# A change to a kernel

A Trainium2 kernel in Tile for eight cores. Each change is traced through the code before it is run; then its result is given, and at the end why.

## The inputs

From the reference program:

~~~python
kernel_name = 'mk_xattn_seq_d1_seqx_r8_48d724'
~~~

The reference program's inputs, by name, type and shape, before any split over the cores:

~~~text
x: bfloat16 [8, 256, 128]
ctx_768: bfloat16 [8, 1601, 96]
L0_xattn_wq1: bfloat16 [128, 1024]
L0_xattn_wk1: bfloat16 [128, 1024]
L0_xattn_wv1: bfloat16 [128, 1024]
L0_xattn_wo1: bfloat16 [1024, 128]
L0_xattn_bo1: bfloat16 [128]
L0_xattn_g1: bfloat16 [128]
L0_xattn_b1: bfloat16 [128]
L0_xattn_wq2: bfloat16 [128, 1024]
L0_xattn_wk2: bfloat16 [96, 1024]
L0_xattn_wv2: bfloat16 [96, 1024]
L0_xattn_wo2: bfloat16 [1024, 128]
L0_xattn_bo2: bfloat16 [128]
L0_xattn_g2: bfloat16 [128]
L0_xattn_b2: bfloat16 [128]
L0_xattn_w_ff1: bfloat16 [128, 1024]
L0_xattn_b_ff1: bfloat16 [1024]
L0_xattn_w_ff2: bfloat16 [512, 128]
L0_xattn_b_ff2: bfloat16 [128]
L0_xattn_g3: bfloat16 [128]
L0_xattn_b3: bfloat16 [128]
~~~

## The kernel

This version passes the check below.

~~~python
from concourse import bass, mybir
BF = mybir.dt.bfloat16
F32 = mybir.dt.float32
I32 = mybir.dt.int32
ACTF = mybir.ActivationFunctionType
OP = mybir.AluOpType
AX = mybir.AxisListType
ET = mybir.EngineType
ALL = ("core_a", "core_b", "hbm")
def input_shard_spec():
    return {"x": (ALL, None, None), "ctx_768": (ALL, None, None)}
def kernel(tc, ins, outs):
    nc = tc.nc
    out = outs[0]
    W = {k[len("L0_xattn_"):]: v for k, v in ins.items() if k.startswith("L0_xattn_")}
    x_d = ins["x"][0, :, :]
    c_d = ins["ctx_768"][0, :, :]
    with (
        tc.sbuf_pool(name="const", bufs=1) as cp,
        tc.sbuf_pool(name="work", bufs=3) as wp,
    ):
        def ct(shape, dt, name):
            return cp.tile(shape, dt, name=name)
        x_sb = ct([128, 2, 128], BF, "x_sb")
        vt1 = ct([2, 128], BF, "vt1")
        vt = ct([128, 128], BF, "vt")
        ident = ct([128, 128], BF, "ident")
        zw = ct([128, 512], BF, "zw")
        wq1 = ct([128, 1024], BF, "wq1")
        wk1 = ct([128, 1024], BF, "wk1")
        wv1 = ct([128, 1024], BF, "wv1")
        wv2 = ct([96, 1024], BF, "wv2")
        wo1 = ct([128, 8, 128], BF, "wo1")
        wo2 = ct([128, 8, 128], BF, "wo2")
        wf1 = ct([128, 1024], BF, "wf1")
        wf2 = ct([128, 4, 128], BF, "wf2")
        cst = ct([128, 13, 96], BF, "cst")
        ones = ct([128, 1], F32, "ones")
        neg_half = ct([128, 2], F32, "neg_half")
        vcol1 = ct([128, 2], F32, "vcol1")
        vcol = ct([128, 15], F32, "vcol")
        rall = ct([128, 2, 2, 16], F32, "rall")
        hT = ct([128, 256], BF, "hT")
        qT1 = ct([128, 2, 8, 128], BF, "qT1")
        kT1 = ct([128, 8, 256], BF, "kT1")
        v1 = ct([128, 2, 16, 65], BF, "v1")
        condT = ct([96, 13, 124], BF, "condT")
        wqT = ct([128, 8, 128], BF, "wqT")
        wkT = ct([128, 8, 96], BF, "wkT")
        A = ct([128, 16, 96], BF, "A")
        V2 = ct([128, 13, 16, 65], BF, "V2")
        x1 = ct([128, 2, 128], F32, "x1")
        x2 = ct([128, 2, 128], F32, "x2")
        h2T = ct([128, 2, 128], BF, "h2T")
        h3T = ct([128, 2, 128], BF, "h3T")
        QT = ct([96, 2, 16, 128], BF, "QT")
        oT = ct([128, 2, 8, 128], BF, "oT")
        y = ct([128, 2, 128], BF, "y")
        every = ct([128, 8, 256], BF, "every")
        on_s = [ct([128, 1024], BF, f"on_s{t}") for t in range(2)]
        on_x = [ct([128, 1024], BF, f"on_x{t}") for t in range(2)]
        gg0 = ct([128, 512], F32, "gg0")
        as0 = ct([128, 512], F32, "as0")
        ge0 = ct([128, 512], F32, "ge0")
        ge1 = ct([128, 512], F32, "ge1")
        Av = A[:].rearrange("p (a b) c -> p a b c", b=2)
        nc.sync.dma_start(out=x_sb[:], in_=x_d.rearrange("(p t) d -> p t d", t=2))
        h0, h1 = slice(0, 512), slice(512, 1024)
        nc.sync.dma_start(out=wq1[:, h0], in_=W["wq1"][:, h0])
        nc.sync.dma_start(out=wk1[:, h0], in_=W["wk1"][:, h0])
        nc.sync.dma_start(out=vt1[0:1, :], in_=W["g1"][:].unsqueeze(0))
        nc.sync.dma_start(out=vt1[1:2, :], in_=W["b1"][:].unsqueeze(0))
        nc.sync.dma_start(out=cst[0:123, :, :], in_=c_d[0:1599, :].rearrange("(p c) d -> p c d", c=13))
        nc.sync.dma_start(out=cst[123:124, 0:2, :], in_=c_d[1599:1601, :].unsqueeze(0))
        nc.sync.dma_start(out=wq1[:, h1], in_=W["wq1"][:, h1])
        nc.sync.dma_start(out=wk1[:, h1], in_=W["wk1"][:, h1])
        nc.sync.dma_start(out=wv1[:], in_=W["wv1"][:, :])
        nc.sync.dma_start_transpose(out=wkT[:], in_=W["wk2"][:, :])
        nc.sync.dma_start_transpose(out=wqT[:], in_=W["wq2"][:, :])
        nc.sync.dma_start(out=wo1[:], in_=W["wo1"][:, :].rearrange("(c p) d -> p c d", p=128))
        nc.sync.dma_start(out=wv2[:], in_=W["wv2"][:, :])
        nc.sync.dma_start(out=wo2[:], in_=W["wo2"][:, :].rearrange("(c p) d -> p c d", p=128))
        nc.sync.dma_start(out=wf1[:], in_=W["w_ff1"][:, :])
        nc.sync.dma_start(out=wf2[:], in_=W["w_ff2"][:, :].rearrange("(c p) d -> p c d", p=128))
        nc.vector.memset(zw[:], 0.0)
        nc.gpsimd.memset(neg_half[:], -0.5)
        nc.gpsimd.memset(ident[:], 0.0)
        nc.gpsimd.affine_select(out=ident[:], in_=ident[:], compare_op=OP.not_equal, fill=1.0,
                                base=0, pattern=[[-1, 128]], channel_multiplier=1)
        nc.vector.memset(vt[:], 0.0)
        nc.gpsimd.memset(condT[:, 2:13, 123:124], 0.0)
        nc.gpsimd.memset(v1[:, :, :, 64:65], 1.0)
        nc.gpsimd.memset(ones[:], 1.0)
        def sel(r):
            return ident[:, r:r + 1].to_broadcast([128, 128])
        P = {}
        def tile_of(tag, shape, dt, name):
            return P[tag].tile(list(shape), dt, name=name, tag=tag)
        def acc(name, shape=(128, 512), dt=F32):
            return tile_of("acc", shape, dt, name)
        def misc(name, shape=(128, 512), dt=F32):
            return tile_of("misc", shape, dt, name)
        def sct(name, shape=(128, 2, 512), dt=F32):
            return tile_of("sc", shape, dt, name)
        def ccopy(eng, o, i):
            if eng == "a":
                nc.scalar.copy(o, i)
            else:
                nc.vector.tensor_copy(o, i)
        def ln_stats(src, mv):
            st = wp.tile([128, 6], F32, name="bnst")
            nc.vector.bn_stats(out=st[:], in_=src)
            nc.vector.bn_aggr(out=mv, in_=st[:])
        def ln_rstd(var, rs, n):
            ve = wp.tile([128, 2], F32, name="ve")
            nc.vector.tensor_scalar(out=ve[:, 0:n], in0=var, scalar1=1e-5, scalar2=None, op0=OP.add)
            nc.gpsimd.tensor_tensor(out=rs, in0=ve[:, 0:n], in1=neg_half[:, 0:n], op=OP.pow)
        def ln_norm(src, mean, rs):
            nrm = wp.tile([128, 128], BF, name="nrm")
            nc.vector.tensor_scalar(out=nrm[:], in0=src, scalar1=mean, scalar2=rs, op0=OP.subtract, op1=OP.mult)
            return nrm
        def ln_T(nrm, vc, hT_out, ptile, eng="v"):
            pt = ptile("pt", (128, 128), BF)
            nc.tensor.transpose(pt[:], nrm[:], ident[:])
            if eng == "a":
                nc.scalar.activation(hT_out, pt[:], ACTF.Identity, bias=vc[:, 1:2], scale=vc[:, 0:1])
                return
            nc.vector.tensor_scalar(out=hT_out, in0=pt[:], scalar1=vc[:, 0:1], scalar2=vc[:, 1:2],
                                    op0=OP.mult, op1=OP.add)
        def ln_a(src):
            mv = wp.tile([128, 2], F32, name="mv")
            rs = wp.tile([128, 1], F32, name="rs")
            ln_stats(src, mv[:])
            ln_rstd(mv[:, 1:2], rs[:], 1)
            return src, mv, rs
        def ln_b(st, vc, hT_out, ptile):
            src, mv, rs = st
            nrm = ln_norm(src, mv[:, 0:1], rs[:])
            ln_T(nrm, vc, hT_out, ptile)
        def cond_T(c0, n, eng, ptile):
            pc = ptile("pc", (96, 1024), BF)
            for i in range(n):
                rows = 124 if c0 + i < 2 else 123
                nc.tensor.transpose(pc[:, i * 124:i * 124 + rows], cst[0:rows, c0 + i, :], ident[0:rows, 0:rows])
            pcv = pc[:, 0:n * 124].rearrange("p (a b) -> p a b", b=124)
            if c0 < 2:
                ccopy(eng, condT[:, c0:2, :], pcv[:, 0:2 - c0, :])
            c1 = max(c0, 2)
            ccopy(eng, condT[:, c1:c0 + n, 0:123], pcv[:, c1 - c0:n, 0:123])
        v2_done = set()
        def v2_chunk(j, c, eng, ptile):
            pb = ptile("pv2")
            nc.tensor.matmul(pb[0:124, :], lhsT=condT[:, c, :], rhs=wv2[:, j * 512:(j + 1) * 512], start=True, stop=True)
            ccopy(eng, V2[0:124, c, 8 * j:8 * j + 8, 0:64], pb[0:124, :].rearrange("p (h d) -> p h d", d=64))
            v2_done.add((j, c))
        def a_build(p0, par, eng, ptile):
            pa = ptile("pa")
            for i in range(4):
                nc.tensor.matmul(pa[:, i * 96:(i + 1) * 96], lhsT=wqT[par * 64:(par + 1) * 64, p0 + i, :],
                                 rhs=wkT[par * 64:(par + 1) * 64, p0 + i, :], start=True, stop=True)
            ccopy(eng, Av[:, p0:p0 + 4, par, :], pa[:, 0:384].rearrange("p (a c) -> p a c", c=96))
        def k_proj(g, eng, ptile):
            pq = ptile("pk")
            for i in range(2):
                nc.tensor.matmul(pq[:, i * 256:(i + 1) * 256], lhsT=wk1[:, (2 * g + i) * 128:(2 * g + i + 1) * 128], rhs=hT[:], start=True, stop=True)
            ccopy(eng, kT1[:, 2 * g:2 * g + 2, :].rearrange("p a b -> p (a b)"), pq[:])
        def q_proj(t, j, eng, ptile):
            pq = ptile("pq")
            for i in range(4):
                nc.tensor.matmul(pq[:, i * 128:(i + 1) * 128], lhsT=wq1[:, (4 * j + i) * 128:(4 * j + i + 1) * 128],
                                 rhs=hT[:, t * 128:(t + 1) * 128], start=True, stop=True)
            ccopy(eng, qT1[:, t, 4 * j:4 * j + 4, :].rearrange("p a b -> p (a b)"), pq[:])
        def v1_proj(c, j, eng, ptile):
            pb = ptile("pv1")
            nc.tensor.matmul(pb[:], lhsT=hT[:, c * 128:(c + 1) * 128], rhs=wv1[:, j * 512:(j + 1) * 512], start=True, stop=True)
            ccopy(eng, v1[:, c, 8 * j:8 * j + 8, 0:64], pb[:].rearrange("p (h d) -> p h d", d=64))
        def self_scores(t, g, neg=None, warm=0):
            sc = sct("sc1")
            for _ in range(warm):
                nc.tensor.matmul(sc[:, 0, :], lhsT=zw[:, 0:128], rhs=zw[:], start=True, stop=True)
            scv = sc[:].rearrange("p b (c a q) -> p b c a q", c=2, a=2)
            for c in range(2):
                for i in range(2):
                    p = 2 * g + i
                    for par in range(2):
                        sl = slice(par * 64, par * 64 + 64)
                        nc.tensor.matmul(scv[:, par, c, i, :], lhsT=kT1[sl, p, c * 128:(c + 1) * 128],
                                         rhs=qT1[sl, t, p, :], start=True, stop=neg is None)
                        if neg is not None:
                            h = 2 * p + par
                            nc.tensor.matmul(scv[:, par, c, i, :], lhsT=neg["sel"][:, h:h + 1].to_broadcast([128, 128]),
                                             rhs=neg["mT"][:], start=False, stop=True)
            e1 = wp.tile([128, 2, 2, 2, 128], BF, name="e1", bufs=8)
            nc.scalar.activation(e1[:].rearrange("p a b c d -> p (a b c d)"), sc[:].rearrange("p a b -> p (a b)"), ACTF.Exp, scale=0.125)
            return e1
        def norm_out(ac, rr, on, g):
            acv = ac[:, 0:260].rearrange("p (h d) -> p h d", d=65)
            nc.vector.reciprocal(rr, acv[:, :, 64])
            nc.vector.tensor_tensor(out=on[:, g * 256:(g + 1) * 256].rearrange("p (h d) -> p h d", d=64), in0=acv[:, :, 0:64],
                                    in1=rr.unsqueeze(2).to_broadcast([128, 4, 64]), op=OP.mult)
        def self_pv(t, g, e1, on, ptile):
            ac = ptile("ac1")
            first = True
            for c in range(2):
                for i in range(2):
                    for par in range(2):
                        hh = 2 * i + par
                        nc.tensor.matmul(ac[:, hh * 65:(hh + 1) * 65], lhsT=e1[:, par, c, i, :], rhs=v1[:, c, 4 * g + hh, :],
                                         start=first, stop=(c == 1), skip_group_check=True)
                        first = False
            norm_out(ac, rall[:, 0, t, 4 * g:4 * g + 4], on, g)
        def o_T(on, t, i0, n, eng, ptile):
            po = ptile("po", (128, 1024), BF)
            for i in range(n):
                nc.tensor.transpose(po[:, i * 128:(i + 1) * 128], on[:, (i0 + i) * 128:(i0 + i + 1) * 128], ident[:])
            ccopy(eng, oT[:, t, i0:i0 + n, :].rearrange("p a b -> p (a b)"), po[:, 0:n * 128])
        def o_proj(ps, wo, t, i0, n, brow=None, xres=None):
            if brow is not None:
                nc.tensor.matmul(ps, lhsT=sel(brow), rhs=vt[:], start=True, stop=False)
            if xres is not None:
                nc.tensor.matmul(ps, lhsT=ident[:], rhs=xres, start=False, stop=False)
            for i in range(i0, i0 + n):
                nc.tensor.matmul(ps, lhsT=oT[:, t, i, :], rhs=wo[:, i, :], start=False, stop=(i == 7))
        def q2_proj(t, g, eng, ptile):
            pq = ptile("pq2")
            for i in range(4):
                nc.tensor.matmul(pq[0:96, i * 128:(i + 1) * 128], lhsT=A[:, 4 * g + i, :], rhs=h2T[:, t, :], start=True, stop=True)
            ccopy(eng, QT[:, t, 4 * g:4 * g + 4, :].rearrange("p a b -> p (a b)"), pq[0:96, :])
        def dummies(sc, n):
            for _ in range(n):
                nc.tensor.matmul(sc[:, 1, :], lhsT=zw[:, 0:128], rhs=zw[:], start=True, stop=True)
        def x_scores(items, neg=None, sc=None):
            if sc is None:
                sc = sct("sc2")
            for i, (t, g, c) in enumerate(items):
                nc.tensor.matmul(sc[0:124, i, :], lhsT=condT[:, c, :], rhs=QT[:, t, 4 * g:4 * g + 4, :],
                                 start=True, stop=neg is None, skip_group_check=neg is not None)
                if neg is not None:
                    for hh in range(4):
                        h = 4 * g + hh
                        nc.tensor.matmul(sc[0:124, i, hh * 128:(hh + 1) * 128], lhsT=neg["sel"][:, h:h + 1].to_broadcast([128, 124]),
                                         rhs=neg["mT"][:], start=False, stop=True, skip_group_check=True)
            return sc
        def x_exp(sc, items):
            n = len(items)
            e2 = wp.tile([128, 2, 4, 128], BF, name="e2", bufs=16)
            nc.scalar.activation(e2[0:124, 0:n].rearrange("p a b c -> p (a b c)"), sc[0:124, 0:n, :].rearrange("p a b -> p (a b)"), ACTF.Exp, scale=0.125)
            return e2
        acs = {}
        def x_pv(e2, i, item, on):
            t, g, c = item
            if c == 0:
                acs[t, g] = acc("ac2")
            ac = acs[t, g]
            kk = 124 if c < 2 else 123
            for hh in range(4):
                nc.tensor.matmul(ac[:, hh * 65:(hh + 1) * 65], lhsT=e2[0:kk, i, hh, :], rhs=V2[0:kk, c, 4 * g + hh, :],
                                 start=(c == 0 and hh == 0), stop=(c == 12), skip_group_check=True)
            if c == 12:
                norm_out(ac, rall[:, 1, t, 4 * g:4 * g + 4], on, g)
        def ff1_bias(k, ps):
            for i in range(4):
                nc.tensor.matmul(ps[:, i * 128:(i + 1) * 128], lhsT=vt[:], rhs=sel(4 + 4 * k + i),
                                 start=(i == 0), stop=False, skip_group_check=True)
        def ff1_main(t, k, ps):
            for i in range(4):
                f = 4 * k + i
                nc.tensor.matmul(ps[:, i * 128:(i + 1) * 128], lhsT=wf1[:, f * 128:(f + 1) * 128], rhs=h3T[:, t, :],
                                 start=False, stop=True, skip_group_check=True)
        def ff2(t, a_src, ge, po):
            u = wp.tile([128, 4, 128], BF, name="u")
            nc.tensor.matmul(po, lhsT=sel(14), rhs=vt[:], start=True, stop=False)
            for hf in range(2):
                fs = slice(256 * hf, 256 * hf + 256)
                nc.vector.tensor_tensor(out=u[:, 2 * hf:2 * hf + 2, :].rearrange("p a b -> p (a b)"), in0=a_src[:, fs], in1=ge[:, fs], op=OP.mult)
                for i in range(2 * hf, 2 * hf + 2):
                    nc.tensor.matmul(po, lhsT=u[:, i, :], rhs=wf2[:, i, :], start=False, stop=(i == 3))
            nc.vector.tensor_tensor(out=y[:, t, :], in0=po, in1=x2[:, t, :], op=OP.add)
        with (
            tc.manual_schedule(engines={ET.PE, ET.Activation, ET.DVE, ET.Pool}),
            tc.psum_pool(name="sc", bufs=2) as P["sc"],
            tc.psum_pool(name="acc", bufs=2) as P["acc"],
            tc.psum_pool(name="misc", bufs=2) as P["misc"],
        ):
            wt = sct("warm")
            for i in range(8):
                nc.tensor.matmul(wt[:, 0, :], lhsT=zw[:, 0:128], rhs=zw[:], start=True, stop=True)
            mv1 = ct([128, 2, 2], F32, "mv1")
            rs1 = ct([128, 2], F32, "rs1")
            for t in range(2):
                ln_stats(x_sb[:, t, :], mv1[:, t, :])
            ln_rstd(mv1[:, :, 1], rs1[:], 2)
            nrm1 = [ln_norm(x_sb[:, t, :], mv1[:, t, 0:1], rs1[:, t:t + 1]) for t in range(2)]
            nc.gpsimd.memset(V2[:, :, :, 64:65], 1.0)
            for i, n in enumerate(["g2", "b2", "bo1"]):
                r = {"g2": 0, "b2": 1, "bo1": 12}[n]
                nc.gpsimd.dma_start(out=vt[r:r + 1, :], in_=W[n][:].unsqueeze(0))
            nc.gpsimd.dma_start(out=vt[4:12, :], in_=W["b_ff1"][:].rearrange("(a b) -> a b", b=128))
            for r, n in ((2, "g3"), (3, "b3"), (13, "bo2"), (14, "b_ff2")):
                nc.gpsimd.dma_start(out=vt[r:r + 1, :], in_=W[n][:].unsqueeze(0))
            pv = misc("pv", (128, 128), BF)
            nc.tensor.transpose(pv[:, 0:2], vt1[:], ident[0:2, 0:2])
            nc.vector.tensor_copy(vcol1[:], pv[:, 0:2])
            ln_T(nrm1[0], vcol1, hT[:, 0:128], misc)
            ln_T(nrm1[1], vcol1, hT[:, 128:256], misc, "a")
            v2q = [(j, c) for j in range(2) for c in range(13)]
            def v2(eng, ptile=misc, n=1):
                for _ in range(n):
                    if v2q:
                        v2_chunk(*v2q.pop(0), eng, ptile)
            e = {}
            q_proj(0, 0, "a", acc)
            k_proj(0, "v", acc)
            q_proj(0, 1, "a", misc)
            k_proj(1, "v", misc)
            e[0, 0] = self_scores(0, 0)
            v1_proj(1, 1, "a", acc)
            k_proj(2, "v", acc)
            e[0, 1] = self_scores(0, 1)
            k_proj(3, "v", misc)
            v1_proj(0, 0, "v", misc)
            e[0, 2] = self_scores(0, 2)
            v1_proj(1, 0, "v", acc)
            v1_proj(0, 1, "v", acc)
            e[0, 3] = self_scores(0, 3)
            self_pv(0, 0, e[0, 0], on_s[0], misc)
            self_pv(0, 1, e[0, 1], on_s[0], misc)
            q_proj(1, 0, "a", acc)
            self_pv(0, 2, e[0, 2], on_s[0], acc)
            o_T(on_s[0], 0, 0, 4, "v", misc)
            e[1, 0] = self_scores(1, 0)
            self_pv(0, 3, e[0, 3], on_s[0], misc)
            ps1 = acc("ps1")
            o_proj(ps1[:, 0:128], wo1, 0, 0, 4, 12, x_sb[:, 0, :])
            o_T(on_s[0], 0, 4, 4, "v", misc)
            o_proj(ps1[:, 0:128], wo1, 0, 4, 4)
            st = ln_a(ps1[:, 0:128])
            e[1, 1] = self_scores(1, 1)
            a_build(0, 0, "v", misc)
            pvc = misc("pvc", (128, 128), BF)
            nc.tensor.transpose(pvc[:, 0:15], vt[0:15, :], ident[0:15, 0:15])
            nc.vector.tensor_copy(vcol[:], pvc[:, 0:15])
            q_proj(1, 1, "a", acc)
            a_build(0, 1, "a", misc)
            src, mv, rs = st
            nrm = ln_norm(src, mv[:, 0:1], rs[:])
            cond_T(0, 8, "v", misc)
            e[1, 2] = self_scores(1, 2)
            ln_T(nrm, vcol[:, 0:2], h2T[:, 0, :], acc)
            cond_T(8, 5, "a", misc)
            q2_proj(0, 0, "a", misc)
            a_build(4, 0, "v", misc)
            self_pv(1, 0, e[1, 0], on_s[1], acc)
            nc.vector.tensor_copy(x1[:, 0, :], ps1[:, 0:128])
            e[1, 3] = self_scores(1, 3)
            items = [(t, g, c) for t in range(2) for g in range(4) for c in range(13)]
            steps = [items[0:1]] + [items[i:i + 2] for i in range(1, 103, 2)] + [items[103:104]]
            scs = {}
            scs[0] = x_scores(steps[0])
            scs[1] = x_scores(steps[1])
            def a_oproj(t, wo, brow, xres, fin):
                ps = misc("psp")
                o_proj(ps[:, 0:128], wo, t, 0, 8, brow, xres)
                fin(ps[:, 0:128])
            def fin1(ps):
                nc.vector.tensor_copy(x1[:, 1, :], ps)
            def fin2(ps):
                nc.vector.tensor_tensor(out=x2[:, 0, :], in0=ps, in1=x1[:, 0, :], op=OP.add)
            lnst = {}
            def lna(key, src):
                lnst[key] = ln_a(src)
            def lnn(key):
                src, mv, rs = lnst[key]
                lnst[key] = ln_norm(src, mv[:, 0:1], rs[:])
            def lnt(key, vc, o):
                ln_T(lnst[key], vc, o, misc)
            def a_ff1(k, dst):
                ps = misc("pf")
                ff1_bias(k, ps)
                ff1_main(0, k, ps)
                nc.vector.tensor_copy(dst[:], ps[:])
            def L(f, *a):
                return lambda: f(*a)
            closed = {}
            def after(t, g):
                return lambda s: closed.get((t, g), 99) < s
            chains = [
                [(s, None, L(v2, "va"[s % 3 == 1])) for s in range(26)],
                [(0, None, L(a_build, 4, 1, "v", misc)), (1, None, L(q2_proj, 0, 1, "v", misc)),
                 (5, None, L(q2_proj, 0, 2, "v", misc)), (7, None, L(q2_proj, 0, 3, "v", misc))],
                [(2 * g, None, L(self_pv, 1, g, e[1, g], on_s[1], misc)) for g in range(1, 4)] + [
                    (9, None, L(o_T, on_s[1], 1, 0, 8, "v", misc)),
                    (11, None, L(a_oproj, 1, wo1, 12, x_sb[:, 1, :], fin1)),
                    (12, None, L(lna, "b2", x1[:, 1, :])),
                    (13, None, L(lnn, "b2")),
                    (15, None, L(lnt, "b2", vcol[:, 0:2], h2T[:, 1, :])),
                ] + [(16 + 2 * g, None, L(q2_proj, 1, g, "v", misc)) for g in range(4)],
                [(27, after(0, 3), L(o_T, on_x[0], 0, 0, 8, "v", misc)),
                 (29, None, L(a_oproj, 0, wo2, 13, None, fin2)),
                 (30, None, L(lna, "a3", x2[:, 0, :])),
                 (31, None, L(lnn, "a3")),
                 (33, None, L(lnt, "a3", vcol[:, 2:4], h3T[:, 0, :])),
                 (34, None, L(a_ff1, 1, gg0)),
                 (36, None, L(a_ff1, 0, as0))],
                [(33 + 7 * g, after(1, g), L(o_T, on_x[1], 1, 2 * g, 2, "v", misc)) for g in range(3)],
            ]
            pend = []
            v2_old = set(v2_done)
            nst = len(steps)
            for s in range(nst):
                e2 = x_exp(scs.pop(s), steps[s])
                if s + 2 < nst:
                    scs[s + 2] = x_scores(steps[s + 2])
                for i, it in enumerate(steps[s]):
                    pend.append((e2, i, it))
                n = 0
                while pend and n < 4 and (pend[0][2][1] // 2, pend[0][2][2]) in v2_old:
                    a = pend.pop(0)
                    x_pv(*a, on_x[a[2][0]])
                    if a[2][2] == 12:
                        closed[a[2][0], a[2][1]] = s
                    n += 1
                v2_old = set(v2_done)
                for ch in chains:
                    if ch and ch[0][0] <= s and (ch[0][1] is None or ch[0][1](s)):
                        ch.pop(0)[2]()
            assert not pend and not v2q and not any(chains)
            big_a = sct("tail_a")
            big_b = sct("tail_b")
            po = big_a[:, 0, 0:128]
            o_proj(po, wo2, 1, 0, 6, 13)
            ff1_bias(1, big_b[:, 0, :])
            ff1_bias(0, big_b[:, 1, :])
            nc.scalar.activation(ge0[:], gg0[:], ACTF.Gelu)
            o_T(on_x[1], 1, 6, 2, "v", misc)
            o_proj(po, wo2, 1, 6, 2)
            nc.vector.tensor_tensor(out=x2[:, 1, :], in0=po, in1=x1[:, 1, :], op=OP.add)
            st = ln_a(x2[:, 1, :])
            ln_b(st, vcol[:, 2:4], h3T[:, 1, :], acc)
            ff1_main(1, 1, big_b[:, 0, :])
            ff1_main(1, 0, big_b[:, 1, :])
            for hf in range(2):
                fs = slice(256 * hf, 256 * hf + 256)
                nc.scalar.activation(ge1[:, fs], big_b[:, 0, fs], ACTF.Gelu)
            pff = misc("pff")
            ff2(0, as0[:], ge0[:], pff[:, 0:128])
            pff = misc("pff")
            ff2(1, big_b[:, 1, :], ge1[:], pff[:, 0:128])
            yf = y[:].rearrange("p a b -> p (a b)")
            with tc.collective(replica_groups=[list(range(8))], shared_outs=[every[:]], sems=1) as cc:
                (recv,) = cc.sems
                cc.remote_dma_broadcast_einops(every[:], yf, remote_sem=recv, repeat="R p f -> S p R f")
                cc.wait_inc(recv, 16, acquire=[every[:]])
        nc.sync.dma_start(out=out[:, :, :].rearrange("r (p t) d -> p r (t d)", t=2), in_=every[:])
~~~

## The check

Each version is built for the chip and then run in the instruction-level simulator with its race detector on. The run must end, and the outputs must be finite and agree with the reference within bounds. A version can fail by a data race, a semaphore race, a deadlock, NaN or inf, wrong values, a read of memory that it has not written, or a refusal by the build. The simulator fills memory that was never written with NaN and refuses most reads of bytes that still belong to an earlier tile. Tile gives a tile its slot at its first write; tiles of one tag take their slots in the order in which the code first writes them, while other ready work may be reordered; a deadlock over slots is found when the kernel is built. The race detector takes semaphore waits and drains, with what follows from them, as order. Queue order serves between TensorE's matmuls and transposes, except in the row-tile case below; on another engine it does not order a compute instruction's write after an earlier compute instruction's read, whatever the distance. It also counts as data races, when nothing orders them, two engines on one PSUM bank and 32-partition quadrant, reads included; two matmuls from different row tiles of one tiling mode into one bank and quadrant; and two Pool instructions in which different Q7 cores both read or both write the same 16 partitions, the cores being counted from each operand's start partition. A wait on an engine's compute instruction covers its earlier compute instructions. Most reads of SBUF or PSUM bytes last written under another tensor's name are refused, padding included.

## Change 1, to the kernel above

~~~diff
--- before.py
+++ after.py
@@ -23,7 +23,8 @@
             return cp.tile(shape, dt, name=name)
         x_sb = ct([128, 2, 128], BF, "x_sb")
         vt1 = ct([2, 128], BF, "vt1")
-        vt = ct([128, 128], BF, "vt")
+        vta = ct([3, 128], BF, "vta")
+        vtb = ct([12, 128], BF, "vtb")
         ident = ct([128, 128], BF, "ident")
         zw = ct([128, 512], BF, "zw")
         wq1 = ct([128, 1024], BF, "wq1")
@@ -38,7 +39,8 @@
         ones = ct([128, 1], F32, "ones")
         neg_half = ct([128, 2], F32, "neg_half")
         vcol1 = ct([128, 2], F32, "vcol1")
-        vcol = ct([128, 15], F32, "vcol")
+        vcol2 = ct([128, 2], F32, "vcol2")
+        vcol3 = ct([128, 2], F32, "vcol3")
         rall = ct([128, 2, 2, 16], F32, "rall")
         hT = ct([128, 256], BF, "hT")
         qT1 = ct([128, 2, 8, 128], BF, "qT1")
@@ -70,11 +72,11 @@
         nc.sync.dma_start(out=wk1[:, h0], in_=W["wk1"][:, h0])
         nc.sync.dma_start(out=vt1[0:1, :], in_=W["g1"][:].unsqueeze(0))
         nc.sync.dma_start(out=vt1[1:2, :], in_=W["b1"][:].unsqueeze(0))
-        nc.sync.dma_start(out=cst[0:123, :, :], in_=c_d[0:1599, :].rearrange("(p c) d -> p c d", c=13))
-        nc.sync.dma_start(out=cst[123:124, 0:2, :], in_=c_d[1599:1601, :].unsqueeze(0))
         nc.sync.dma_start(out=wq1[:, h1], in_=W["wq1"][:, h1])
         nc.sync.dma_start(out=wk1[:, h1], in_=W["wk1"][:, h1])
         nc.sync.dma_start(out=wv1[:], in_=W["wv1"][:, :])
+        nc.sync.dma_start(out=cst[0:123, :, :], in_=c_d[0:1599, :].rearrange("(p c) d -> p c d", c=13))
+        nc.sync.dma_start(out=cst[123:124, 0:2, :], in_=c_d[1599:1601, :].unsqueeze(0))
         nc.sync.dma_start_transpose(out=wkT[:], in_=W["wk2"][:, :])
         nc.sync.dma_start_transpose(out=wqT[:], in_=W["wq2"][:, :])
         nc.sync.dma_start(out=wo1[:], in_=W["wo1"][:, :].rearrange("(c p) d -> p c d", p=128))
@@ -87,12 +89,11 @@
         nc.gpsimd.memset(ident[:], 0.0)
         nc.gpsimd.affine_select(out=ident[:], in_=ident[:], compare_op=OP.not_equal, fill=1.0,
                                 base=0, pattern=[[-1, 128]], channel_multiplier=1)
-        nc.vector.memset(vt[:], 0.0)
         nc.gpsimd.memset(condT[:, 2:13, 123:124], 0.0)
         nc.gpsimd.memset(v1[:, :, :, 64:65], 1.0)
         nc.gpsimd.memset(ones[:], 1.0)
-        def sel(r):
-            return ident[:, r:r + 1].to_broadcast([128, 128])
+        def sel(rows, r):
+            return ident[0:rows, r:r + 1].to_broadcast([rows, 128])
         P = {}
         def tile_of(tag, shape, dt, name):
             return P[tag].tile(list(shape), dt, name=name, tag=tag)
@@ -148,11 +149,20 @@
             c1 = max(c0, 2)
             ccopy(eng, condT[:, c1:c0 + n, 0:123], pcv[:, c1 - c0:n, 0:123])
         v2_done = set()
+        deferred = []
         def v2_chunk(j, c, eng, ptile):
             pb = ptile("pv2")
             nc.tensor.matmul(pb[0:124, :], lhsT=condT[:, c, :], rhs=wv2[:, j * 512:(j + 1) * 512], start=True, stop=True)
-            ccopy(eng, V2[0:124, c, 8 * j:8 * j + 8, 0:64], pb[0:124, :].rearrange("p (h d) -> p h d", d=64))
-            v2_done.add((j, c))
+            def evac():
+                ccopy(eng, V2[0:124, c, 8 * j:8 * j + 8, 0:64], pb[0:124, :].rearrange("p (h d) -> p h d", d=64))
+                v2_done.add((j, c))
+            if eng == "a":
+                deferred.append(evac)
+            else:
+                evac()
+        def flush():
+            while deferred:
+                deferred.pop(0)()
         def a_build(p0, par, eng, ptile):
             pa = ptile("pa")
             for i in range(4):
@@ -216,7 +226,7 @@
             ccopy(eng, oT[:, t, i0:i0 + n, :].rearrange("p a b -> p (a b)"), po[:, 0:n * 128])
         def o_proj(ps, wo, t, i0, n, brow=None, xres=None):
             if brow is not None:
-                nc.tensor.matmul(ps, lhsT=sel(brow), rhs=vt[:], start=True, stop=False)
+                nc.tensor.matmul(ps, lhsT=sel(*brow[1:]), rhs=brow[0][:], start=True, stop=False)
             if xres is not None:
                 nc.tensor.matmul(ps, lhsT=ident[:], rhs=xres, start=False, stop=False)
             for i in range(i0, i0 + n):
@@ -260,7 +270,7 @@
                 norm_out(ac, rall[:, 1, t, 4 * g:4 * g + 4], on, g)
         def ff1_bias(k, ps):
             for i in range(4):
-                nc.tensor.matmul(ps[:, i * 128:(i + 1) * 128], lhsT=vt[:], rhs=sel(4 + 4 * k + i),
+                nc.tensor.matmul(ps[:, i * 128:(i + 1) * 128], lhsT=vtb[:], rhs=sel(12, 2 + 4 * k + i),
                                  start=(i == 0), stop=False, skip_group_check=True)
         def ff1_main(t, k, ps):
             for i in range(4):
@@ -269,7 +279,7 @@
                                  start=False, stop=True, skip_group_check=True)
         def ff2(t, a_src, ge, po):
             u = wp.tile([128, 4, 128], BF, name="u")
-            nc.tensor.matmul(po, lhsT=sel(14), rhs=vt[:], start=True, stop=False)
+            nc.tensor.matmul(po, lhsT=sel(12, 11), rhs=vtb[:], start=True, stop=False)
             for hf in range(2):
                 fs = slice(256 * hf, 256 * hf + 256)
                 nc.vector.tensor_tensor(out=u[:, 2 * hf:2 * hf + 2, :].rearrange("p a b -> p (a b)"), in0=a_src[:, fs], in1=ge[:, fs], op=OP.mult)
@@ -292,12 +302,11 @@
             ln_rstd(mv1[:, :, 1], rs1[:], 2)
             nrm1 = [ln_norm(x_sb[:, t, :], mv1[:, t, 0:1], rs1[:, t:t + 1]) for t in range(2)]
             nc.gpsimd.memset(V2[:, :, :, 64:65], 1.0)
-            for i, n in enumerate(["g2", "b2", "bo1"]):
-                r = {"g2": 0, "b2": 1, "bo1": 12}[n]
-                nc.gpsimd.dma_start(out=vt[r:r + 1, :], in_=W[n][:].unsqueeze(0))
-            nc.gpsimd.dma_start(out=vt[4:12, :], in_=W["b_ff1"][:].rearrange("(a b) -> a b", b=128))
-            for r, n in ((2, "g3"), (3, "b3"), (13, "bo2"), (14, "b_ff2")):
-                nc.gpsimd.dma_start(out=vt[r:r + 1, :], in_=W[n][:].unsqueeze(0))
+            for r, n in enumerate(["bo1", "g2", "b2"]):
+                nc.gpsimd.dma_start(out=vta[r:r + 1, :], in_=W[n][:].unsqueeze(0))
+            nc.gpsimd.dma_start(out=vtb[2:10, :], in_=W["b_ff1"][:].rearrange("(a b) -> a b", b=128))
+            for r, n in ((0, "g3"), (1, "b3"), (10, "bo2"), (11, "b_ff2")):
+                nc.gpsimd.dma_start(out=vtb[r:r + 1, :], in_=W[n][:].unsqueeze(0))
             pv = misc("pv", (128, 128), BF)
             nc.tensor.transpose(pv[:, 0:2], vt1[:], ident[0:2, 0:2])
             nc.vector.tensor_copy(vcol1[:], pv[:, 0:2])
@@ -313,8 +322,8 @@
             k_proj(0, "v", acc)
             q_proj(0, 1, "a", misc)
             k_proj(1, "v", misc)
+            v1_proj(1, 1, "a", acc)
             e[0, 0] = self_scores(0, 0)
-            v1_proj(1, 1, "a", acc)
             k_proj(2, "v", acc)
             e[0, 1] = self_scores(0, 1)
             k_proj(3, "v", misc)
@@ -328,36 +337,39 @@
             q_proj(1, 0, "a", acc)
             self_pv(0, 2, e[0, 2], on_s[0], acc)
             o_T(on_s[0], 0, 0, 4, "v", misc)
-            e[1, 0] = self_scores(1, 0)
             self_pv(0, 3, e[0, 3], on_s[0], misc)
             ps1 = acc("ps1")
-            o_proj(ps1[:, 0:128], wo1, 0, 0, 4, 12, x_sb[:, 0, :])
-            o_T(on_s[0], 0, 4, 4, "v", misc)
-            o_proj(ps1[:, 0:128], wo1, 0, 4, 4)
+            o_proj(ps1[:, 0:128], wo1, 0, 0, 4, (vta, 3, 0), x_sb[:, 0, :])
+            e[1, 0] = self_scores(1, 0)
+            o_T(on_s[0], 0, 4, 2, "v", misc)
+            o_proj(ps1[:, 0:128], wo1, 0, 4, 2)
+            o_T(on_s[0], 0, 6, 2, "v", misc)
+            o_proj(ps1[:, 0:128], wo1, 0, 6, 2)
             st = ln_a(ps1[:, 0:128])
+            pvc = misc("pvc", (128, 128), BF)
+            nc.tensor.transpose(pvc[:, 0:3], vta[:], ident[0:3, 0:3])
+            nc.vector.tensor_copy(vcol2[:], pvc[:, 1:3])
+            cond_T(0, 8, "a", acc)
             e[1, 1] = self_scores(1, 1)
             a_build(0, 0, "v", misc)
-            pvc = misc("pvc", (128, 128), BF)
-            nc.tensor.transpose(pvc[:, 0:15], vt[0:15, :], ident[0:15, 0:15])
-            nc.vector.tensor_copy(vcol[:], pvc[:, 0:15])
-            q_proj(1, 1, "a", acc)
-            a_build(0, 1, "a", misc)
+            a_build(0, 1, "v", misc)
+            cond_T(8, 5, "a", acc)
             src, mv, rs = st
             nrm = ln_norm(src, mv[:, 0:1], rs[:])
-            cond_T(0, 8, "v", misc)
-            e[1, 2] = self_scores(1, 2)
-            ln_T(nrm, vcol[:, 0:2], h2T[:, 0, :], acc)
-            cond_T(8, 5, "a", misc)
+            dummies(P["sc"].tile([128, 2, 512], F32, name="scd", tag="sc"), 2)
+            ln_T(nrm, vcol2, h2T[:, 0, :], misc)
+            q_proj(1, 1, "a", misc)
             q2_proj(0, 0, "a", misc)
+            nc.vector.tensor_copy(x1[:, 0, :], ps1[:, 0:128])
+            self_pv(1, 0, e[1, 0], on_s[1], misc)
             a_build(4, 0, "v", misc)
-            self_pv(1, 0, e[1, 0], on_s[1], acc)
-            nc.vector.tensor_copy(x1[:, 0, :], ps1[:, 0:128])
-            e[1, 3] = self_scores(1, 3)
             items = [(t, g, c) for t in range(2) for g in range(4) for c in range(13)]
             steps = [items[0:1]] + [items[i:i + 2] for i in range(1, 103, 2)] + [items[103:104]]
             scs = {}
             scs[0] = x_scores(steps[0])
+            e[1, 2] = self_scores(1, 2)
             scs[1] = x_scores(steps[1])
+            e[1, 3] = self_scores(1, 3)
             def a_oproj(t, wo, brow, xres, fin):
                 ps = misc("psp")
                 o_proj(ps[:, 0:128], wo, t, 0, 8, brow, xres)
@@ -374,6 +386,10 @@
                 lnst[key] = ln_norm(src, mv[:, 0:1], rs[:])
             def lnt(key, vc, o):
                 ln_T(lnst[key], vc, o, misc)
+            def vc3():
+                pc3 = misc("pc3", (128, 128), BF)
+                nc.tensor.transpose(pc3[:, 0:2], vtb[0:2, :], ident[0:2, 0:2])
+                nc.vector.tensor_copy(vcol3[:], pc3[:, 0:2])
             def a_ff1(k, dst):
                 ps = misc("pf")
                 ff1_bias(k, ps)
@@ -390,16 +406,17 @@
                  (5, None, L(q2_proj, 0, 2, "v", misc)), (7, None, L(q2_proj, 0, 3, "v", misc))],
                 [(2 * g, None, L(self_pv, 1, g, e[1, g], on_s[1], misc)) for g in range(1, 4)] + [
                     (9, None, L(o_T, on_s[1], 1, 0, 8, "v", misc)),
-                    (11, None, L(a_oproj, 1, wo1, 12, x_sb[:, 1, :], fin1)),
+                    (11, None, L(a_oproj, 1, wo1, (vta, 3, 0), x_sb[:, 1, :], fin1)),
                     (12, None, L(lna, "b2", x1[:, 1, :])),
                     (13, None, L(lnn, "b2")),
-                    (15, None, L(lnt, "b2", vcol[:, 0:2], h2T[:, 1, :])),
+                    (15, None, L(lnt, "b2", vcol2, h2T[:, 1, :])),
                 ] + [(16 + 2 * g, None, L(q2_proj, 1, g, "v", misc)) for g in range(4)],
                 [(27, after(0, 3), L(o_T, on_x[0], 0, 0, 8, "v", misc)),
-                 (29, None, L(a_oproj, 0, wo2, 13, None, fin2)),
+                 (29, None, L(a_oproj, 0, wo2, (vtb, 12, 10), None, fin2)),
                  (30, None, L(lna, "a3", x2[:, 0, :])),
+                 (30, None, L(vc3)),
                  (31, None, L(lnn, "a3")),
-                 (33, None, L(lnt, "a3", vcol[:, 2:4], h3T[:, 0, :])),
+                 (33, None, L(lnt, "a3", vcol3, h3T[:, 0, :])),
                  (34, None, L(a_ff1, 1, gg0)),
                  (36, None, L(a_ff1, 0, as0))],
                 [(33 + 7 * g, after(1, g), L(o_T, on_x[1], 1, 2 * g, 2, "v", misc)) for g in range(3)],
@@ -409,6 +426,7 @@
             nst = len(steps)
             for s in range(nst):
                 e2 = x_exp(scs.pop(s), steps[s])
+                flush()
                 if s + 2 < nst:
                     scs[s + 2] = x_scores(steps[s + 2])
                 for i, it in enumerate(steps[s]):
@@ -428,7 +446,7 @@
             big_a = sct("tail_a")
             big_b = sct("tail_b")
             po = big_a[:, 0, 0:128]
-            o_proj(po, wo2, 1, 0, 6, 13)
+            o_proj(po, wo2, 1, 0, 6, (vtb, 12, 10))
             ff1_bias(1, big_b[:, 0, :])
             ff1_bias(0, big_b[:, 1, :])
             nc.scalar.activation(ge0[:], gg0[:], ACTF.Gelu)
@@ -436,7 +454,7 @@
             o_proj(po, wo2, 1, 6, 2)
             nc.vector.tensor_tensor(out=x2[:, 1, :], in0=po, in1=x1[:, 1, :], op=OP.add)
             st = ln_a(x2[:, 1, :])
-            ln_b(st, vcol[:, 2:4], h3T[:, 1, :], acc)
+            ln_b(st, vcol3, h3T[:, 1, :], acc)
             ff1_main(1, 1, big_b[:, 0, :])
             ff1_main(1, 0, big_b[:, 1, :])
             for hf in range(2):
~~~

### Trace

1. Diff, hunk by hunk.
 - `vt` [128,128] becomes `vta` [3,128] and `vtb` [12,128]; `vcol` becomes `vcol2`, `vcol3` [128,2].
 - The two `cst` loads move behind `wv1` on the sync queue.
 - `memset(vt)` goes; `sel(rows, r)` takes a row count.
 - `v2_chunk` with eng "a" defers its copy into `deferred`; `flush()` drains it.
 - `o_proj`, `ff1_bias`, `ff2` use the new tiles and row numbers.
 - Bias rows are loaded by `gpsimd.dma_start` into the new rows.
 - `v1_proj(1, 1)` moves before `e[0, 0]`; `e[1, 0]` moves behind the first `o_proj`; the second `o_T` is split 2+2.
 - `pvc`, both `cond_T`, `q_proj(1, 1)`, `a_build(0, 1)`, `ln_T` and `self_pv(1, 0)` change place, tag or engine; `dummies` on a new "sc" tile `scd` is added.
 - `e[1, 2]` and `e[1, 3]` (tag "sc") move among `scs[0]` and `scs[1]`.
 - `vc3` (tag "misc") joins chain 3; `flush()` follows `x_exp` in the loop; the tail takes the new operands.

2. New bias tiles: is every byte written before it is read? `enumerate(["bo1", "g2", "b2"])` fills rows 0, 1, 2 of `vta`. `vtb[2:10]` takes the eight `b_ff1` rows, and rows 0, 1, 10, 11 take g3, b3, bo2, b_ff2. That is 3 of 3 and 12 of 12 rows, so the memset is not missed.

3. Indices. `(vta, 3, 0)` selects bo1, `(vtb, 12, 10)` bo2, and `sel(12, 11)` b_ff2. `sel(12, 2 + 4 * k + i)` spans 2..9 for k = 0, 1. The contraction is 3 or 12 rows on both operands. `vcol2` copies `pvc[:, 1:3]`, which is g2 and b2; `vcol3` copies `pc3[:, 0:2]`, g3 and b3. `ln_T` slices `vc[:, 0:1]` and `vc[:, 1:2]`, legal on both tiles. The odd width 3 of the `pvc` transpose can, by the Trainium skill's PSUM page, zero the half-word after the last element; that is column 3 of the same tile, which nothing reads.

4. Deferred V2 copies: can "misc" (2 slots) run out? The copy is deferred at s = 1, 4, 7, ..., 25. Other misc tiles opened later in those steps: s = 1 `q2_proj(0,1)`; s = 4 `self_pv(1,2)`; s = 7 `q2_proj(0,3)`; s = 10 and 13 none; s = 16 `q2_proj(1,0)`; s = 22 `q2_proj(1,3)`; s = 25 none. At most one besides `pb`, so two slots suffice until `flush()` in the next step. The last deferred chunk, from s = 25, is flushed at s = 26.

5. Does deferral change when `x_pv` may run? Formerly a chunk of step s entered `v2_old` at the end of step s+1's pv loop. Now `flush()` in step s+1 runs before `v2_old = set(v2_done)`, so it enters at the same point. The `pend` schedule and the 16 `e2` buffers are unaffected. Chain 3 gains one entry and, starting after (0,3) closes around s = 30, still finishes well below 53 steps; the assertion holds.

6. "acc" around `ps1`: `ps1` stays live until `tensor_copy(x1[:, 0, :], ps1...)`. Between them `cond_T(0, 8, "a", acc)` and `cond_T(8, 5, "a", acc)` share the other slot one after the other. The second waits for ACT copies that precede it in the code and depend only on earlier transposes. Each `pc` is 1024 bf16, 2048 bytes, one bank. No cycle there.

7. "misc" in the same stretch: the two `o_T`, `pvc`, two `a_build`, `ln_T`, `q_proj(1, 1)`, `q2_proj(0, 0)`, `self_pv(1, 0)`, `a_build(4, 0)` each evacuate right after their matmuls or transposes. `scd` has only its two matmuls, so its "sc" slot frees after them.

8. "sc" has `bufs=2`, each tile [128,2,512] F32 = two banks; 4 + 2 + 2 banks for sc, acc, misc fill all eight, so there is no third place. New order of first writes:
 - `scs[0] = x_scores(steps[0])`: takes one slot. Its only reader is `x_exp(scs.pop(s), steps[s])` at s = 0, in the loop.
 - `e[1, 2] = self_scores(1, 2)`: takes the second slot; its Exp follows at once, and the slot frees.
 - `scs[1] = x_scores(steps[1])`: takes that slot. Its reader is `x_exp` at s = 1.
 - `e[1, 3] = self_scores(1, 3)`: needs an "sc" slot while `scs[0]` and `scs[1]` hold both.

9. Can one of the two be released first? The first release would be the Exp of `x_exp` at s = 0, on ScalarE. The Exp of `e[1, 3]` is also on ScalarE and stands before it in the code. The block is `tc.manual_schedule(engines={ET.PE, ET.Activation, ET.DVE, ET.Pool})`, whose listed engines include Activation; read by its name, ScalarE keeps the written order. Then the matmuls of `e[1, 3]` wait for the release of `scs[0]`, that waits for `x_exp(0)`, that stands behind the Exp of `e[1, 3]`, and that needs those matmuls. The cycle is closed, on every schedule that keeps ScalarE's order.

10. Did the old order have this? It issued `e[1, 3]` before `scs[0]` and `scs[1]`, so only two sc tiles were ever held there. In the loop, `x_exp(scs.pop(s))` precedes `scs[s + 2]`, again two. The three-tile demand is new. One escape remains: if the builder could lift `x_exp(0)` ahead of the Exp of `e[1, 3]`, the slot would free. The meaning of `manual_schedule` is not printed, so that is a small doubt.

11. Remaining places. `e1` has 8 buffers and eight tiles in all. `e[1, 0]` after the first `o_proj` needs an sc slot freed by earlier Exps, and `qT1[:, 1, 0:4]` is written by `q_proj(1, 0)` before it. `q_proj(1, 1)` comes after `e[1, 1]`, as before; `e[1, 1]` reads pairs 2, 3 only, and `e[1, 2]` with pairs 4, 5 comes after `q_proj(1, 1)`. `condT` is filled before `scs[0]`. `q2_proj(0, 0)` reads `A[:, 0:4]`, built by both `a_build(0, ...)` calls before it. No unwritten read appears.

12. Weighing: bias tiles, deferral and reordered operands hold. The one fault is three simultaneous "sc" tiles over two slots with ScalarE in written order, which would be met at build time as a slot deadlock, before any value is computed. The forecast is a deadlock.

Verdict before the run: it deadlocks (chance of passing: 6 in 100).

### Result

The version deadlocked.

~~~text
concourse.bass_interp.DeadlockException: Deadlock detected!
Tile sc1_501 (needed by I-502, InstMatmult from kernel.py::197) is waiting for a slot of tag 'sc' of pool 'sc' (bufs=2); all of that tag's slots are held by sc2_485, sc2_498.
If the tiles on a line above must be live at the same time, raise bufs= for their tag or give some of them another tag.
Core 0, ins I-503, InstMatmult from kernel.py::197 deadlocked waiting for instruction I-502, InstMatmult from kernel.py::197 to start in instruction I-503
Core 0, ins I-504, InstMatmult from kernel.py::197 deadlocked waiting for instruction I-503, InstMatmult from kernel.py::197 to start in instruction I-504
Core 0, ins I-506, InstMatmult from kernel.py::197 deadlocked waiting for instruction I-504, InstMatmult from kernels/tile_own_4
~~~

## Trying a fix

Steps 8 and 9 found this. The waiting `sc1_501`, needed by I-502, is the tile of `e[1, 3] = self_scores(1, 3)`; the holders `sc2_485` and `sc2_498` are `scs[0]` and `scs[1]`, with `bufs=2`. The message is cut after I-506. `e[1, 3]` must precede `scs[1]`.

~~~diff
--- before.py
+++ after.py
@@ -369,6 +369,6 @@
             scs[0] = x_scores(steps[0])
             e[1, 2] = self_scores(1, 2)
+            e[1, 3] = self_scores(1, 3)
             scs[1] = x_scores(steps[1])
-            e[1, 3] = self_scores(1, 3)
             def a_oproj(t, wo, brow, xres, fin):
                 ps = misc("psp")
~~~

`scs[0]` keeps one slot, while `e[1, 2]`, `e[1, 3]` and `scs[1]` take the other in turn, each of the first two freed by its own Exp. At most two "sc" tiles are then held, and the loop also holds two. `qT1` and `kT1` are complete by then. What remains is a fault that the deadlock hid, such as the 3-row and 12-row bias matmuls accumulating with 128-row ones; that is a small risk. Chance of passing: 88 in 100.

The patched version passed the check.

The run confirms that the reorder is enough; no other fault shows in the check, though the patched version was not run on a chip. It cures the fault for the check and gives up only the place of `scs[1]` ahead of `e[1, 3]`. "`e[1, 3]` must precede `scs[1]`" is too strong: its matmuls could also follow `x_exp` of step 0. No single hunk is proven alone.

## Why change 1 failed

A tile of a tag can be written first only while fewer than `bufs` others are unreleased, and the reader that would release one must not itself wait for that write, through data or through an engine's kept order. `bufs=2` and the written order, which `tc.manual_schedule` likely keeps on ScalarE, set that here. Before change 1 both self-attention tiles were written, and had their Exps, ahead of `scs[0]` and `scs[1]`, so the two long-held tiles came last.

On a chip. The build stops while the instructions are being ordered, so no program exists and nothing reaches a chip.

The trace in hindsight. Steps 8 and 9 decided it. The result settles step 10's doubt whether `x_exp` of step 0 could be lifted ahead; it was not.

Step 4 is incomplete, not false: its list leaves out s = 19. No other misc tile opens there, since the `q2_proj(1, g)` entries of chain 2 fall at s = 16, 18, 20 and 22. Its conclusion of at most one tile besides `pb` stands.

Step 9 read `manual_schedule` by its name, a guess. The patched version passes without testing that reading, since it no longer asks for a third slot.

To carry over. When a change moves a producer among others of one pool tag, list the tiles written but not yet released at each first write, and check that the reader which frees a slot does not stand behind the instruction that waits for one.
